# A change to a kernel

A Trainium2 kernel in raw Bass. Each change is traced through the code before it is run; then its result is given, and at the end why.

## The inputs

From the reference program:

~~~python
kernel_name = 'mk_macaron_d1_jaxref_r8_0fcd1f'
~~~

The reference program's inputs, by name, type and shape:

~~~text
L0_attn_u: float32 [8, 512, 128]
L0_attn_W_in: float32 [772, 128]
L0_attn_conv_w: float32 [512, 1, 4]
L0_attn_conv_b: float32 [512]
L0_attn_dt_bias: float32 [4]
L0_attn_A_log: float32 [4]
L0_attn_D_param: float32 [4]
L0_attn_norm_w: float32 [256]
L0_attn_W_out: float32 [128, 256]
L0_ffn_router_w: float32 [128, 64]
L0_ffn_router_b: float32 [64]
L0_ffn_w1: float32 [64, 128, 32]
L0_ffn_b1: float32 [64, 32]
L0_ffn_w2: float32 [64, 32, 128]
L0_ffn_b2: float32 [64, 128]
L0_ffn_sw1: float32 [2, 128, 256]
L0_ffn_sb1: float32 [2, 256]
L0_ffn_sw2: float32 [2, 256, 128]
L0_ffn_sb2: float32 [2, 128]
~~~

## The kernel

This version passes the check below. Parts that the changes do not touch are left out, as marked.

~~~python
import numpy as np
import concourse.bass as bass
from concourse import mybir
from contextlib import ExitStack
F32 = mybir.dt.float32
F32R = mybir.dt.float32r
ALU = mybir.AluOpType
ACT = mybir.ActivationFunctionType
AX = mybir.AxisListType
P = 128
D = 128
BATCHES, SEQ = 8, 512
TOKENS = BATCHES * SEQ
TILES = TOKENS // P
TPB = SEQ // P
E, HE = 64, 32
ES, HS = 2, 256
TOPK = 8
EPS = 1e-5
ROUTED = E * HE // P
SHARED = ES * HS // P
BLOCKS = ROUTED + SHARED
EPB = P // HE
RING = 4
LAG = 3
DI = 256
NH, HD = 4, 64
NS = 128
ZW = DI
CB = (DI + 2 * NS) // P
TAPS = 4
ORDER = []
for _q in range(SHARED):
    ORDER += [("routed", _q * (ROUTED // SHARED) + _r) for _r in range(ROUTED // SHARED)]
    ORDER.append(("shared", ROUTED + _q))
class Signal:
    def __init__(self, sem, credit):
        self.sem, self.credit = sem, credit
    def at(self, n):
        return n + (1 + self.credit)
def done(signal, n):
    return signal.sem, signal.at(n)
class Signals:
    def __init__(self, nc, ctx, phase, names, credits=()):
        self.all = {}
        for name in names:
            self.all[name] = Signal(ctx.enter_context(nc.semaphore(f"{phase}_{name}")), 0)
        for name, credit in dict(credits).items():
            self.all[name] = Signal(ctx.enter_context(nc.semaphore(f"{phase}_{name}")), credit)
    def __getitem__(self, name):
        return self.all[name]
    def give_credits(self, eng):
        for s in self.all.values():
            if s.credit:
                eng.sem_inc(s.sem, s.credit)
class Tensors:
    pass
N_COLS = BLOCKS + CB + DI // P
N_ROWS = E + 3 * NH
def prepare_phase(nc, m, a):
    with ExitStack() as ctx:
        def sb(name, shape, dt=F32):
            return ctx.enter_context(nc.sbuf_tensor(f"prep_{name}", shape, dt))
# ... lines 64 to 74 left out
        ps = ctx.enter_context(nc.psum_tensor("prep_ps", [P, 8, 512], F32))
# ... lines 76 to 79 left out
        with nc.Block() as block:
# ... lines 81 to 96 left out
            def _(act):
                def rows_in(lo, hi, src):
                    act.dma_start(col_rows[lo:hi, :], src).then_inc(s["small_in"].sem, 16)
                rows_in(0, ROUTED, a["b1"].rearrange("(b e) h -> b (e h)", e=EPB))
                rows_in(ROUTED, BLOCKS, a["sb1"].rearrange("e (b h) -> (e b) h", h=P))
                rows_in(BLOCKS, BLOCKS + CB, a["conv_b"].rearrange("(b p) -> b p", p=P))
                rows_in(BLOCKS + CB, N_COLS, a["norm_w"].rearrange("(b p) -> b p", p=P))
                def vals_in(lo, hi, src):
                    act.dma_start(row_vals[0:1, lo:hi], src.rearrange("(a n) -> a n", a=1)
                                  ).then_inc(s["small_in"].sem, 16)
# ... lines 107 to 119 left out
                act.wait_ge(s["cols_ps"].sem, 1)
                nc.scalar.activation(m.cols[:, :], ps[:, 0, 0:N_COLS], ACT.Copy).then_inc(s["cols"].sem, 1)
                act.wait_ge(s["rows_ps"].sem, 1)
                nc.scalar.activation(m.rows[:, :], ps[:, 1, 0:N_ROWS], ACT.Copy).then_inc(s["rows"].sem, 1)
                act.wait_ge(s["rows"].sem, 1)
                nc.scalar.activation(m.a_neg[:, :], m.rows[:, E + NH:E + 2 * NH], ACT.Exp
                                     ).then_inc(s["exp_a"].sem, 1)
                act.wait_ge(s["z_ps"].sem, 1)
                nc.scalar.activation(m.wz_hi[:, :], ps[:, 2, 0:ZW + NH], ACT.Copy).then_inc(s["z_hi"].sem, 1)
                act.wait_ge(s["taps_ps"].sem, 1)
                nc.scalar.activation(m.wc_hi[:, :], ps[:, 3:3 + CB, :], ACT.Copy
                                     ).then_inc(s["taps_hi"].sem, 1)
                act.wait_ge(s["w2_in"].sem, 32)
                nc.scalar.activation(m.w2_hi[:, :], w2_raw[:, :], ACT.Copy).then_inc(s["w2_hi"].sem, 1)
                act.wait_ge(s["w1_in"].sem, 32)
                nc.scalar.activation(m.w1_hi[:, :], w1_raw[:, :], ACT.Copy).then_inc(s["w1_hi"].sem, 1)
            @block.gpsimd
            def _(pool):
                nc.gpsimd.memset(m.b2q[:, :], 0.0).then_inc(s["b2q_zeroed"].sem, 1)
                nc.gpsimd.memset(m.minus_half[:, :], -0.5)
                nc.gpsimd.memset(m.ones[:, :], 1.0).then_inc(s["zeroed"].sem, 1)
                pool.wait_ge(s["zeroed"].sem, 1)
                nc.gpsimd.affine_select(out=m.ident[:, :], in_=m.ones[:, :], compare_op=ALU.is_equal,
                                        fill=0.0, base=0, pattern=[[-1, P]], channel_multiplier=1
# ... lines 144 to 147 left out
                nc.gpsimd.affine_select(out=m.after[:, :], in_=m.ones[:, :], compare_op=ALU.is_gt,
                                        fill=0.0, base=0, pattern=[[-1, P]], channel_multiplier=1
                                        ).then_inc(s["consts"].sem, 1)
                pool.wait_ge(s["b2q_zeroed"].sem, 1)
                b2_v = a["b2"].rearrange("(j q) d -> q j d", q=4)
                for q in range(4):
# ... lines 154 to 182 left out
            def _(dve):
# ... lines 184 to 200 left out
                for b in range(DI // P):
                    c = BLOCKS + CB + b
                    nc.vector.tensor_scalar(m.wout[:, b, :], ps[:, 7, b * P:(b + 1) * P],
                                            m.cols[:, c:c + 1], None, ALU.mult)
                dve.wait_ge(s["sb2_ps"].sem, 1)
                nc.vector.tensor_scalar(m.half_sb2[:, :], ps[:, 0, 0:1], 0.5, None, ALU.mult)
                dve.wait_ge(s["w2_hi"].sem, 1)
                nc.vector.tensor_tensor(m.w2_lo[:, :], w2_raw[:, :], m.w2_hi[:, :].bitcast(F32), ALU.subtract)
                dve.wait_ge(s["w1_hi"].sem, 1)
                nc.vector.tensor_tensor(m.w1_lo[:, :], w1_raw[:, :], m.w1_hi[:, :].bitcast(F32), ALU.subtract)
SLOTS = 2 * BLOCKS
TAIL = LAG + 2
FILLS = 2 + CB
FILL_AT = [6, 7, 9, 12, 15, 18]
TILE_SLOTS = 4
AT = dict(stats=0, moments=1, xn=2, xnT=4, xT_lo=5, dt=6, neg_abs=7,
          r_stats=2, r_moments=3, r_xn0=5, r_xn1=6, r_xnT0=7, r_xnT1=8, logits=10, peak=11, exp=12,
          top=13, rest=14, cwq0=16, cwq1=15, xn_hi1=17, cwT1=19, xn_hi0=22, cwT0=26,
          softplus=13, time=14, sums=15, seg_rhs=[15, 15, 16, 16], seg=[16, 17, 18, 18], seg_exp=18,
          pre=20, mix=21, main=22, y=23, state_dec=21, yT=25, out=27,
          ffn_y0=BLOCKS + LAG, ffn_y1=2 * BLOCKS + LAG)
USES_A = [f"fill{f}" for f in range(FILLS)] + ["state0", "state1", "out0", "state2", "out1", "out2", "out3"]
USES_C = ["seg0", "seg2", "tok0", "tok1", "yT0", "tok2", "yT1", "tok3", "yT2", "yT3"]
USES_D = ["seg1", "seg3", "y0", "y1", "y2", "y3"]
USES_B = [("xnT", "ssm"), ("dt", "ssm"), ("r_xnT0", "router0"), ("r_xnT1", "router1"), ("logits", "router"),
          ("sums", "ssm"), ("cwT1", "router1"), ("ffn_yT0", "ffn0"), ("cwT0", "router0"), ("ffn_yT1", "ffn1")]
def parts(i):
    p = {"ssm": 0 <= i < BATCHES, "router0": i + 2 < BATCHES, "router1": i >= 1,
         "ffn0": 0 <= i + 1 < BATCHES, "ffn1": i >= 1}
    p["router"] = p["router0"] or p["router1"]
    return p
def counts(i):
    p = parts(i)
    ffns = p["ffn0"] + p["ffn1"]
    return {"blocks": ffns * BLOCKS, "gates": ffns * ROUTED, "runs": ffns,
            "a": p["ssm"] * len(USES_A), "b": sum(p[part] for _, part in USES_B),
            "c": p["ssm"] * len(USES_C), "d": p["ssm"] * len(USES_D)}
class Iteration:
    def __init__(self, eng, like, i=None):
        self.i = like if i is None else i
        self.like, self.has = like, parts(like)
        self.sides = [side for side in range(2) if self.has[f"router{side}"]]
        self.uses_b = [name for name, part in USES_B if self.has[part]]
        def before(kind):
            size, count = counts(like)[kind], sum(counts(k)[kind] for k in range(-2, like))
            return count if i is None else eng.snap(i * size + (count - like * size))
        self.blocks, self.gates, self.runs = before("blocks"), before("gates"), before("runs")
        self.before_a, self.before_b = before("a"), before("b")
        self.before_c, self.before_d = before("c"), before("d")
    def block(self, n):
        if 0 <= n < 2 * BLOCKS and self.has[f"ffn{n // BLOCKS}"]:
            side = n // BLOCKS
            return n % BLOCKS, self.blocks + (n if self.has["ffn0"] else n - BLOCKS), side
        return None
    def gate(self, n):
        k, _, side = self.block(n)
        before = ROUTED if side and self.has["ffn0"] else 0
        return self.gates + (before + sum(kind == "routed" for kind, _ in ORDER[:k + 1]) - 1)
    def run(self, side):
        return self.runs + (1 if side and self.has["ffn0"] else 0)
    def last_block(self, side):
        return self.blocks + (BLOCKS * (1 + (side and self.has["ffn0"])) - 1)
    def ffn_batch(self, side):
        return self.i - 1 if side else self.i + 1
    def router_batch(self, side):
        return self.i - 1 if side else self.i + 2
    def ffn1_before(self):
        return self.runs - (2 if self.like > 1 else 1)
    def ssm_tile(self, t):
        return self.i * TPB + t
    def a(self, name):
        return self.before_a + USES_A.index(name)
    def b(self, name):
        return self.before_b + self.uses_b.index(name)
    def c(self, name):
        return self.before_c + USES_C.index(name)
    def d(self, name):
        return self.before_d + USES_D.index(name)
def main_phase(nc, m, out):
    with ExitStack() as ctx:
        def sb(name, shape, dt=F32):
            return ctx.enter_context(nc.sbuf_tensor(name, shape, dt))
        def bank(name):
            return ctx.enter_context(nc.psum_tensor(name, [P, 512], F32))
        xn_hi, xn_lo = sb("xn_hi", [P, 2, SEQ], F32R), sb("xn_lo", [P, 2, SEQ], F32R)
        weights = sb("weights", [P, 2, SEQ])
        hidden = sb("hidden", [P, RING, SEQ])
        hid_hi, hid_lo = sb("hid_hi", [P, RING, SEQ], F32R), sb("hid_lo", [P, RING, SEQ], F32R)
        ffn_y = sb("ffn_y", [P, SEQ])
        r_stats = sb("r_stats", [P, 2 * TPB, 6])
        r_moments = sb("r_moments", [P, 2 * TPB, 2])
# ... lines 292 to 295 left out
        logits = sb("logits_sb", [P, 2 * TPB, E])
        peak = sb("peak", [P, 2 * TPB])
# ... lines 298 to 304 left out
        stats = sb("stats", [P, TPB, 6])
        moments = sb("moments", [P, TPB, 2])
        var_eps = sb("var_eps", [P, TPB])
        rstd = sb("rstd", [P, TPB])
        xn = sb("xn", [P, TPB, D])
        xT_hi, xT_lo = sb("xT_hi", [P, pad + SEQ], F32R), sb("xT_lo", [P, pad + SEQ], F32R)
        gate = sb("gate", [P, TPB, DI])
        chan = sb("chan", [P, CB, SEQ])
        dt_raw = sb("dt_raw", [P, TPB * NH])
        neg_abs, exp_na, u = sb("neg_abs", [P, TPB * NH]), sb("exp_na", [P, TPB * NH]), sb("u", [P, TPB * NH])
# ... lines 315 to 322 left out
        tok = sb("tok", [P, 2, DI + NS + P])
        dx, dx_after = sb("dx", [P, 2, DI]), sb("dx_after", [P, 2, DI])
        skip, y_in, y = sb("skip", [P, 2, DI]), sb("y_in", [P, DI]), sb("y", [P, 2, DI])
        square = sb("square", [P, DI])
        sum_sq, mean_sq, inv_rms = sb("sum_sq", [P, TPB]), sb("mean_sq", [P, TPB]), sb("inv_rms", [P, TPB])
        yT = sb("yT", [P, 2, DI])
        state, state_dec = sb("state", [P, 2, DI]), sb("state_dec", [P, DI])
        up_ps = [bank("up0_ps"), bank("up1_ps")]
        acc_ps, cw_ps = bank("acc_ps"), bank("cw_ps")
        a_ps, b_ps, c_ps, d_ps = bank("a_ps"), bank("b_ps"), bank("c_ps"), bank("d_ps")
        s = Signals(nc, ctx, "main", [
            "dve_held", "pool_held",
            "zeroed", "up_ready", "hi_ready", "shuffled", "stored",
            "a_ready", "b_ready", "c_ready", "d_ready",
            "r_stats", "r_moments", "r_var", "r_rstd", "r_xn0", "r_xn1", "xn_hi0", "xn_hi1",
            "xn_lo0", "xn_lo1", "weights0", "weights1",
            "logits", "peak", "shifted", "probs", "top", "rest", "top_sum", "top_inv", "top_probs",
            "cwq0", "cwq1",
            "stats", "moments", "var_eps", "rstd", "xn", "xT_hi",
            "neg_abs", "exp_na", "ln_u", "u", "u_inv", "u_fix", "ln1p", "dt", "dA", "dt_after",
            "seg_rhs", "dx", "dx_after", "skip", "cb_mask", "mix", "state", "y_sum", "yg", "state_dec",
            "mean_sq", "inv_rms", "x_updated"],
            {"silu_done": 2, "gated": 1, "lo_ready": RING, "down_done": RING, "ffn_y": 1,
             "a_read": 1, "b_read": 1, "c_read": 1, "d_read": 1, "sum_sq": 1})
        out_v = out.rearrange("b (t p) d -> b p t d", p=P)
        def heads(ap):
            return ap.unsqueeze(2).to_broadcast([P, NH, HD])
        def by_head(ap):
            return ap.rearrange("p (h d) -> p h d", h=NH)
        def x_of(b, t):
            return m.x[:, bass.ds(b * SEQ + t * D, D)]
        def x_batch(b):
            return m.x[:, bass.ds(b * SEQ, SEQ)]
        def tiles_of(it):
            return slice(it.sides[0] * TPB, (it.sides[-1] + 1) * TPB)
        def tile_at(n, at):
            t, odd = divmod(n - at, TILE_SLOTS)
            return t if not odd and 0 <= t < TPB else None
        def iterations(eng, step):
            def run(it, prev):
                for n in range(SLOTS):
                    if prev and n < TAIL:
                        step(prev, SLOTS + n)
                    step(it, n)
            first, last = 2, BATCHES - 3
            prev = None
            for i in range(-2, first):
                it = Iteration(eng, i)
                run(it, prev)
                prev = it
            with eng.Fori(first, last + 1) as i:
                run(Iteration(eng, first, i), Iteration(eng, first, i - 1))
            prev = Iteration(eng, last)
            for i in range(last + 1, BATCHES + 1):
                it = Iteration(eng, i)
                run(it, prev)
                prev = it
            for n in range(TAIL):
                step(prev, SLOTS + n)
        with nc.Block() as block:
            @block.sync
            def _(sp):
                def step(it, n):
                    if n == AT["ffn_y1"] + 1 and it.has["ffn1"]:
                        sp.wait_ge(*done(s["x_updated"], it.run(1)))
                        sp.dma_start(out_v[it.ffn_batch(1)], x_batch(it.ffn_batch(1)).rearrange(
                            "p (t d) -> p t d", d=D)).then_inc(s["stored"].sem, 16)
                iterations(sp, step)
                sp.wait_ge(s["stored"].sem, 16 * BATCHES)
            @block.tensor
            def _(pe):
                def up(it, n):
                    k, i, side = it.block(n)
                    j = ORDER[k][1]
                    wh, wl = m.w1_hi[:, j * P:(j + 1) * P], m.w1_lo[:, j * P:(j + 1) * P]
                    if k == 0:
                        pe.wait_ge(*done(s[f"xn_lo{side}"], it.ffn_batch(side)))
                    pe.wait_ge(*done(s["silu_done"], i - 2))
                    o = up_ps[n % 2][:, :]
                    nc.tensor.matmul(o, wh, xn_hi[:, side, :], start=True, stop=False)
                    nc.tensor.matmul(o, wh, xn_lo[:, side, :], start=False, stop=False)
                    nc.tensor.matmul(o, wl, xn_hi[:, side, :], start=False, stop=True
                                     ).then_inc(s["up_ready"].sem, 1)
                def down(it, n):
                    k, i, side = it.block(n)
                    j = ORDER[k][1]
                    wh, wl = m.w2_hi[:, j * P:(j + 1) * P], m.w2_lo[:, j * P:(j + 1) * P]
                    if k == 0:
                        pe.wait_ge(*done(s[f"weights{side}"], it.ffn_batch(side)))
                        pe.wait_ge(*done(s["ffn_y"], it.run(side) - 1))
                        nc.tensor.matmul(acc_ps[:, :], m.b2q[:, :], weights[:, side, :],
                                         start=True, stop=False)
                    pe.wait_ge(*done(s["lo_ready"], i))
                    nc.tensor.matmul(acc_ps[:, :], wh, hid_hi[:, n % RING, :], start=False, stop=False)
                    nc.tensor.matmul(acc_ps[:, :], wh, hid_lo[:, n % RING, :], start=False, stop=False)
                    nc.tensor.matmul(acc_ps[:, :], wl, hid_hi[:, n % RING, :], start=False,
                                     stop=k == BLOCKS - 1).then_inc(s["down_done"].sem, 1)
                def bank_b(it, name):
                    pe.wait_ge(*done(s["b_read"], it.b(name) - 1))
                def transposed(o, tiles, sem):
                    for t, tile in enumerate(tiles):
                        last = nc.tensor.transpose(o[:, t * P:(t + 1) * P], tile, m.ident[:, :])
                    last.then_inc(sem, 1)
                def router(it, n):
                    for side in it.sides:
# ... lines 428 to 462 left out
                def ssm(it, n):
                    b = it.i
                    if n == AT["xnT"]:
                        bank_b(it, "xnT")
                        pe.wait_ge(*done(s["xn"], b))
                        transposed(b_ps, [xn[:, t, :] for t in range(TPB)], s["b_ready"].sem)
                    if n == AT["dt"]:
# ... lines 470 to 544 left out
                def step(it, n):
                    if it.block(n):
                        up(it, n)
                    if it.has["ssm"]:
                        ssm(it, n)
                    router(it, n)
                    for side in range(2):
                        if n == AT[f"ffn_y{side}"] + 1 and it.has[f"ffn{side}"]:
                            bank_b(it, f"ffn_yT{side}")
                            pe.wait_ge(*done(s["ffn_y"], it.run(side)))
                            transposed(b_ps, [ffn_y[:, t * P:(t + 1) * P] for t in range(TPB)],
                                       s["b_ready"].sem)
                    if it.block(n - LAG):
                        down(it, n - LAG)
                iterations(pe, step)
            @block.scalar
            def _(act):
                def exps(it):
                    nc.scalar.preload_act_table_set("natural_log_exp_and_others")
                    if it.sides:
                        r = tiles_of(it)
                        act.wait_ge(*done(s["shifted"], it.i + 2))
                        nc.scalar.activation(probs[:, r, :], logits[:, r, :], ACT.Exp
                                             ).then_inc(s["probs"].sem, 1)
                    if it.has["ssm"]:
                        act.wait_ge(*done(s["neg_abs"], it.i))
                        nc.scalar.activation(exp_na[:, :], neg_abs[:, :], ACT.Exp).then_inc(s["exp_na"].sem, 1)
                        act.wait_ge(*done(s["exp_na"], it.i))
                        nc.scalar.activation(ln_u[:, :], exp_na[:, :], ACT.Ln, bias=1.0
                                             ).then_inc(s["ln_u"].sem, 1)
                    if it.has["ffn0"] or it.has["ssm"]:
                        nc.scalar.preload_act_table(ACT.Silu)
                def decays(it):
                    nc.scalar.preload_act_table(ACT.Exp)
                    act.wait_ge(*done(s["b_ready"], it.b("sums")))
                    nc.scalar.activation(decay[:, :, :, :].rearrange("p i t h -> p (i t h)"),
                                         b_ps[:, 0:3 * TPB * NH], ACT.Exp).then_inc(s["b_read"].sem, 1)
                    for t in range(TPB):
                        bank, ready, read, use = ((d_ps, s["d_ready"], s["d_read"], it.d) if t % 2 else
                                                  (c_ps, s["c_ready"], s["c_read"], it.c))
                        act.wait_ge(*done(ready, use(f"seg{t}")))
                        nc.scalar.activation(seg[:, t, :, :].rearrange("p h t -> p (h t)"), bank[:, :],
                                             ACT.Exp).then_inc(read.sem, 1)
                    nc.scalar.preload_act_table(ACT.Silu)
# ... lines 589 to 605 left out
                def ssm(it, n):
                    if n == AT["xnT"]:
                        act.wait_ge(*done(s["b_ready"], it.b("xnT")))
                        nc.scalar.activation(xT_hi[:, pad:], b_ps[:, :], ACT.Copy).then_inc(s["xT_hi"].sem, 1)
                    for f in range(FILLS):
                        if n == FILL_AT[f]:
                            act.wait_ge(*done(s["a_ready"], it.a(f"fill{f}")))
                            if f < 2:
                                nc.scalar.activation(gate[:, 2 * f:2 * f + 2, :].rearrange("p t c -> p (t c)"),
                                                     a_ps[:, :], ACT.Silu).then_inc(s["a_read"].sem, 1)
                            else:
                                c = BLOCKS + f - 2
                                nc.scalar.activation(chan[:, f - 2, :], a_ps[:, :], ACT.Silu,
                                                     bias=m.cols[:, c:c + 1]).then_inc(s["a_read"].sem, 1)
                    t = tile_at(n, AT["pre"])
                    if t is not None:
                        if t >= 2:
                            act.wait_ge(*done(s["skip"], it.ssm_tile(t - 2)))
                        act.wait_ge(*done(s["c_ready"], it.c(f"tok{t}")))
                        nc.scalar.activation(tok[:, t % 2, :], c_ps[:, :], ACT.Copy).then_inc(s["c_read"].sem, 1)
                    t = tile_at(n, AT["yT"])
                    if t is not None:
                        act.wait_ge(*done(s["sum_sq"], it.ssm_tile(t - 1)))
                        act.wait_ge(*done(s["c_ready"], it.c(f"yT{t}")))
                        nc.scalar.activation(yT[:, t % 2, :], c_ps[:, 0:DI], ACT.Copy
                                             ).then_inc(s["c_read"].sem, 1)
                        nc.scalar.activation(square[:, :], y[:, t % 2, :], ACT.Square,
                                             accum_out=sum_sq[:, t:t + 1]).then_inc(s["sum_sq"].sem, 1)
                def step(it, n):
                    for side in range(2):
                        if n == AT[f"ffn_y{side}"] and it.has[f"ffn{side}"]:
                            act.wait_ge(*done(s["down_done"], it.last_block(side)))
                            nc.scalar.activation(ffn_y[:, :], acc_ps[:, :], ACT.Identity,
                                                 bias=m.half_sb2[:, 0:1], scale=0.5).then_inc(s["ffn_y"].sem, 1)
                    if it.block(n):
                        k, i, _ = it.block(n)
                        j = ORDER[k][1]
                        act.wait_ge(*done(s["lo_ready"], i - RING))
                        act.wait_ge(*done(s["up_ready"], i))
                        nc.scalar.activation(hidden[:, n % RING, :], up_ps[n % 2][:, :], ACT.Silu,
                                             bias=m.cols[:, j:j + 1]).then_inc(s["silu_done"].sem, 1)
                    if it.block(n - 1):
                        k, i, _ = it.block(n - 1)
                        if ORDER[k][0] == "routed":
                            act.wait_ge(*done(s["gated"], it.gate(n - 1)))
                        else:
                            act.wait_ge(*done(s["silu_done"], i))
                        act.wait_ge(*done(s["down_done"], i - RING))
                        nc.scalar.activation(hid_hi[:, (n - 1) % RING, :], hidden[:, (n - 1) % RING, :],
                                             ACT.Copy).then_inc(s["hi_ready"].sem, 1)
                    if n == AT["exp"]:
                        exps(it)
                    if n == AT["seg_exp"] and it.has["ssm"]:
                        decays(it)
                    if it.has["ssm"]:
                        ssm(it, n)
                    router(it, n)
                iterations(act, step)
            @block.vector
            def _(dve):
                def aggregate(stats, moments, tiles, stats_done, moments_done, n):
                    dve.wait_ge(*done(stats_done, n))
                    dve.sem_inc(s["dve_held"].sem, 1)
                    for t in tiles:
                        last = nc.vector.bn_aggr(moments[:, t, :], stats[:, t, :])
                    last.then_inc(moments_done.sem, 1)
                def normed(out_of, x, moments, rstd, tiles, sem):
                    for t, tile in enumerate(tiles):
                        last = nc.vector.tensor_scalar(out_of(t), x(t), moments[:, tile, 0:1],
                                                       rstd[:, tile:tile + 1], ALU.subtract, ALU.mult)
                    last.then_inc(sem, 1)
                def router(it, n):
                    r = tiles_of(it)
                    run = it.i + 2
                    if n == AT["r_stats"]:
                        if it.has["router1"]:
                            dve.wait_ge(*done(s["a_read"], it.i * len(USES_A) - 1))
                        for side in it.sides:
                            for t in range(TPB):
                                last = nc.vector.bn_stats(r_stats[:, side * TPB + t, :],
                                                          x_of(it.router_batch(side), t))
                        last.then_inc(s["r_stats"].sem, 1)
                    if n == AT["r_moments"]:
                        aggregate(r_stats, r_moments, range(r.start, r.stop), s["r_stats"], s["r_moments"], run)
# ... lines 690 to 696 left out
                    if n == AT["logits"]:
                        dve.wait_ge(*done(s["b_ready"], it.b("logits")))
                        nc.vector.tensor_tensor(
                            logits[:, r, :],
# ... lines 701 to 703 left out
                    if n == AT["peak"]:
                        dve.wait_ge(*done(s["b_read"], it.b("logits")))
                        nc.vector.tensor_reduce(peak[:, r], logits[:, r, :], AX.X, ALU.max
                                                ).then_inc(s["peak"].sem, 1)
                    if n == AT["top"]:
                        dve.wait_ge(*done(s["probs"], run))
# ... lines 710 to 723 left out
                def softplus(b):
                    dve.wait_ge(*done(s["exp_na"], b))
                    nc.vector.tensor_scalar(u[:, :], exp_na[:, :], 1.0, None, ALU.add
                                            ).then_inc(s["u"].sem, 1)
                    dve.wait_ge(*done(s["u"], b))
                    nc.vector.scalar_tensor_tensor(u_err[:, :], u[:, :], 1.0, exp_na[:, :],
                                                   ALU.subtract, ALU.subtract)
                    nc.vector.reciprocal(u_inv[:, :], u[:, :]).then_inc(s["u_inv"].sem, 1)
                    dve.wait_ge(*done(s["u_inv"], b))
                    nc.vector.tensor_tensor(u_err[:, :], u_err[:, :], u_inv[:, :], ALU.mult
                                            ).then_inc(s["u_fix"].sem, 1)
                def time_steps(b):
# ... lines 736 to 740 left out
                    nc.vector.scalar_tensor_tensor(dt[:, :, :].rearrange("p t h -> p (t h)"),
                                                   dt_raw[:, :], 0.0, ln_u[:, :], ALU.max, ALU.add
                                                   ).then_inc(s["dt"].sem, 1)
                    dve.wait_ge(*done(s["dt"], b))
                    nc.vector.tensor_tensor(dA[:, :, :], dt[:, :, :],
                                            m.a_neg[:, :].unsqueeze(1).to_broadcast([P, TPB, NH]), ALU.mult
                                            ).then_inc(s["dA"].sem, 1)
                def ssm(it, n):
                    b = it.i
                    if n == AT["stats"]:
                        dve.wait_ge(*done(s["x_updated"], it.ffn1_before()))
                        for t in range(TPB):
                            last = nc.vector.bn_stats(stats[:, t, :], x_of(b, t))
                        last.then_inc(s["stats"].sem, 1)
                    if n == AT["moments"]:
                        aggregate(stats, moments, range(TPB), s["stats"], s["moments"], b)
# ... lines 757 to 759 left out
                               s["xn"].sem)
                    if n == AT["xT_lo"]:
                        dve.wait_ge(*done(s["xT_hi"], b))
                        nc.vector.tensor_tensor(xT_lo[:, pad:], b_ps[:, :], xT_hi[:, pad:].bitcast(F32),
                                                ALU.subtract).then_inc(s["b_read"].sem, 1)
                    if n == AT["dt"]:
                        dve.wait_ge(*done(s["b_ready"], it.b("dt")))
                        nc.vector.tensor_tensor(
                            dt_raw[:, :].rearrange("p (t h) -> p t h", h=NH),
# ... lines 769 to 771 left out
                    if n == AT["neg_abs"]:
                        dve.wait_ge(*done(s["b_read"], it.b("dt")))
                        nc.vector.scalar_tensor_tensor(neg_abs[:, :], dt_raw[:, :], -1.0, dt_raw[:, :],
                                                       ALU.mult, ALU.min).then_inc(s["neg_abs"].sem, 1)
                    if n == AT["softplus"]:
                        softplus(b)
# ... lines 778 to 811 left out
                def y_of(it, t):
# ... lines 813 to 816 left out
                                                heads(decay[:, 0, t, :]), ALU.mult)
                    dve.wait_ge(*done(s["skip"], it.ssm_tile(t)))
                    nc.vector.tensor_tensor(y[:, t % 2, :], skip[:, t % 2, :], d_ps[:, 0:DI], ALU.add
                                            ).then_inc(s["d_read"].sem, 1)
                    dve.wait_ge(*done(s["d_read"], it.d(f"y{t}")))
                    if t:
                        nc.vector.tensor_tensor(y[:, t % 2, :], y[:, t % 2, :], y_in[:, :], ALU.add
                                                ).then_inc(s["y_sum"].sem, 1)
                        dve.wait_ge(*done(s["y_sum"], b * (TPB - 1) + (t - 1)))
                    nc.vector.tensor_tensor(y[:, t % 2, :], y[:, t % 2, :], gate[:, t, :], ALU.mult
                                            ).then_inc(s["yg"].sem, 1)
                def step(it, n):
                    routed = it.block(n) and ORDER[it.block(n)[0]][0] == "routed"
                    if routed:
                        k, i, side = it.block(n)
                        if k == 0:
                            dve.wait_ge(*done(s[f"weights{side}"], it.ffn_batch(side)))
                        dve.wait_ge(*done(s["gated"], it.gate(n) - 1))
                        dve.sem_inc(s["dve_held"].sem, 1)
                        nc.vector.stream_shuffle(cw_ps[:, :], weights[:, side, :], [ORDER[k][1]] * 32
                                                 ).then_inc(s["shuffled"].sem, 1)
                    if it.has["ssm"]:
                        ssm(it, n)
                    if it.sides:
                        router(it, n)
                    for side in range(2):
                        if n == AT[f"ffn_y{side}"] + 1 and it.has[f"ffn{side}"]:
                            dve.wait_ge(*done(s["b_ready"], it.b(f"ffn_yT{side}")))
                            nc.vector.tensor_tensor(x_batch(it.ffn_batch(side)), b_ps[:, :],
                                                    x_batch(it.ffn_batch(side)), ALU.add
                                                    ).then_inc(s["x_updated"].sem, 1)
                            dve.wait_ge(*done(s["x_updated"], it.run(side)))
                            dve.sem_inc(s["b_read"].sem, 1)
                    if routed:
                        dve.wait_ge(*done(s["shuffled"], it.gate(n)))
                        dve.wait_ge(*done(s["silu_done"], i))
                        nc.vector.tensor_tensor(hidden[:, n % RING, :], hidden[:, n % RING, :], cw_ps[:, :],
                                                ALU.mult).then_inc(s["gated"].sem, 1)
                iterations(dve, step)
            @block.gpsimd
            def _(pool):
                s.give_credits(pool)
                nc.gpsimd.memset(xT_hi[:, 0:pad].bitcast(F32), 0.0)
                nc.gpsimd.memset(xT_lo[:, 0:pad].bitcast(F32), 0.0)
                nc.gpsimd.memset(cwq[:, :, :, :], 0.0).then_inc(s["zeroed"].sem, 1)
                pool.wait_ge(s["zeroed"].sem, 1)
                def inverse_root(var, moments, out, tiles, moments_done, var_done, out_done, n):
                    pool.wait_ge(*done(moments_done, n))
                    pool.sem_inc(s["pool_held"].sem, 1)
                    nc.gpsimd.tensor_scalar(var[:, tiles], moments[:, tiles, 1], 1.0, EPS, ALU.mult, ALU.add
                                            ).then_inc(var_done.sem, 1)
                    pool.wait_ge(*done(var_done, n))
                    nc.gpsimd.tensor_tensor(out[:, tiles], var[:, tiles], m.minus_half[:, tiles], ALU.pow
                                            ).then_inc(out_done.sem, 1)
                def router(it, n):
# ... lines 872 to 874 left out
                    if n == AT["peak"]:
                        pool.wait_ge(*done(s["peak"], run))
                        nc.gpsimd.tensor_tensor(logits[:, r, :], logits[:, r, :],
                                                peak[:, r].unsqueeze(2).to_broadcast([P, r.stop - r.start, E]),
                                                ALU.subtract).then_inc(s["shifted"].sem, 1)
                    if n == AT["rest"]:
                        pool.wait_ge(*done(s["rest"], run))
                        nc.gpsimd.tensor_tensor(probs[:, r, :], probs[:, r, :], rest[:, r, :], ALU.subtract
                                                ).then_inc(s["top_probs"].sem, 1)
                    for side in it.sides:
                        if n == AT[f"cwq{side}"]:
                            pool.wait_ge(*done(s["top_inv"], run))
                            pool.wait_ge(*done(s["top_probs"], run))
                            for t in range(side * TPB, (side + 1) * TPB):
                                last = nc.gpsimd.tensor_tensor(
# ... lines 890 to 892 left out
                        if n == AT[f"xn_hi{side}"]:
                            pool.wait_ge(*done(s[f"xn_hi{side}"], it.router_batch(side)))
                            nc.gpsimd.tensor_tensor(xn_lo[:, side, :], r_xT[:, side, :],
                                                    xn_hi[:, side, :].bitcast(F32), ALU.subtract
                                                    ).then_inc(s[f"xn_lo{side}"].sem, 1)
                def ssm(it, n):
                    b = it.i
                    if n == AT["moments"]:
                        inverse_root(var_eps, moments, rstd, slice(0, TPB), s["moments"], s["var_eps"],
                                     s["rstd"], b)
                    for t in range(TPB):
                        if n == AT["seg_rhs"][t]:
                            pool.wait_ge(*done(s["dA"], b))
                            nc.gpsimd.tensor_tensor(seg_rhs[:, t, :, :],
                                                    dA[:, t, :].unsqueeze(2).to_broadcast([P, NH, P]),
                                                    m.upto[:, :].unsqueeze(1).to_broadcast([P, NH, P]),
                                                    ALU.mult).then_inc(s["seg_rhs"].sem, 1)
                    if n == AT["seg_exp"] + 1:
                        pool.wait_ge(*done(s["b_read"], it.b("sums")))
                        nc.gpsimd.tensor_tensor(dt_after[:, :, :], dt[:, :, :], decay[:, 1, :, :], ALU.mult
                                                ).then_inc(s["dt_after"].sem, 1)
                    t = tile_at(n, AT["pre"])
                    if t is not None:
                        x_tok = by_head(tok[:, t % 2, 0:DI])
                        pool.wait_ge(*done(s["dt_after"], b))
                        pool.wait_ge(*done(s["c_read"], it.c(f"tok{t}")))
                        if t < TPB - 1:
                            nc.gpsimd.tensor_tensor(by_head(dx_after[:, t % 2, :]), x_tok,
                                                    heads(dt_after[:, t, :]), ALU.mult
                                                    ).then_inc(s["dx_after"].sem, 1)
                        nc.gpsimd.tensor_tensor(by_head(dx[:, t % 2, :]), x_tok, heads(dt[:, t, :]), ALU.mult
                                                ).then_inc(s["dx"].sem, 1)
                        nc.gpsimd.tensor_tensor(by_head(skip[:, t % 2, :]), x_tok,
                                                heads(m.rows[:, E + 2 * NH:E + 3 * NH]), ALU.mult
                                                ).then_inc(s["skip"].sem, 1)
                    t = tile_at(n, AT["state_dec"])
                    if t is not None and 1 <= t < TPB - 1:
                        pool.wait_ge(*done(s["state"], b * (TPB - 1) + (t - 1)))
                        nc.gpsimd.tensor_tensor(by_head(state_dec[:, :]), by_head(state[:, (t - 1) % 2, :]),
                                                heads(decay[:, 2, t, :]), ALU.mult
                                                ).then_inc(s["state_dec"].sem, 1)
                    t = tile_at(n, AT["yT"])
                    if t is not None:
                        i = slice(t, t + 1)
                        pool.wait_ge(*done(s["sum_sq"], it.ssm_tile(t)))
                        pool.sem_inc(s["pool_held"].sem, 1)
                        nc.gpsimd.tensor_scalar(mean_sq[:, i], sum_sq[:, i], 1.0 / DI, EPS, ALU.mult, ALU.add
                                                ).then_inc(s["mean_sq"].sem, 1)
                        pool.wait_ge(*done(s["mean_sq"], it.ssm_tile(t)))
                        nc.gpsimd.tensor_tensor(inv_rms[:, i], mean_sq[:, i], m.minus_half[:, 0:1], ALU.pow
                                                ).then_inc(s["inv_rms"].sem, 1)
                def step(it, n):
                    if it.block(n - 1):
                        _, i, _ = it.block(n - 1)
                        pool.wait_ge(*done(s["hi_ready"], i))
                        nc.gpsimd.tensor_tensor(hid_lo[:, (n - 1) % RING, :], hidden[:, (n - 1) % RING, :],
                                                hid_hi[:, (n - 1) % RING, :].bitcast(F32), ALU.subtract
                                                ).then_inc(s["lo_ready"].sem, 1)
                    if it.has["ssm"]:
                        ssm(it, n)
                    if it.sides:
                        router(it, n)
                iterations(pool, step)
def program(nc, arrays, out):
    with ExitStack() as ctx:
        m = Tensors()
        def sb(name, shape, dt=F32):
            return ctx.enter_context(nc.sbuf_tensor(name, shape, dt))
        m.x = sb("x_res", [P, TOKENS // P * D])
        m.w1_hi, m.w1_lo = sb("w1_hi", [P, BLOCKS * P], F32R), sb("w1_lo", [P, BLOCKS * P], F32R)
        m.w2_hi, m.w2_lo = sb("w2_hi", [P, BLOCKS * P], F32R), sb("w2_lo", [P, BLOCKS * P], F32R)
        m.wz_hi, m.wz_lo = sb("wz_hi", [P, ZW + NH], F32R), sb("wz_lo", [P, ZW + NH], F32R)
        m.wc_hi = sb("wc_hi", [P, CB * TAPS * P], F32R)
# ... lines 966 to 973 left out
        m.ident, m.upto, m.after = sb("ident", [P, P]), sb("upto", [P, P]), sb("after", [P, P])
# ... lines 975 to 977 left out
_NAMES = {"L0_attn_u": "u", "L0_attn_W_in": "W_in", "L0_attn_conv_w": "conv_w", "L0_attn_conv_b": "conv_b",
# ... lines 979 to 983 left out
def kernel(**inputs):
# ... lines 985 to 990 left out
    for name, short in _NAMES.items():
        arr = _np.ascontiguousarray(inputs[name])
        arrays[f"in_{short}"] = arr
        aps[short] = nc.dram_tensor(f"in_{short}", arr.shape, _mybir.dt.from_np(arr.dtype),
                                    kind="ExternalInput").ap()
    out = nc.dram_tensor("out_x", (BATCHES, SEQ, D), _mybir.dt.float32, kind="ExternalOutput").ap()
# ... lines 997 to 1000 left out
~~~

## The check

Each version is built for the chip and then run in the instruction-level simulator with its race detector on. The run must end, and the outputs must be finite and agree with the reference within bounds. A version can fail by a data race, a semaphore race, a deadlock, NaN or inf, wrong values, a read of memory that it has not written, or a refusal by the build. The simulator fills memory that was never written with NaN and refuses most reads of bytes that still belong to an earlier tile.

## Change 1, to the kernel above

~~~diff
--- before.py
+++ after.py
@@ -21,8 +21,8 @@
 SHARED = ES * HS // P
 BLOCKS = ROUTED + SHARED
 EPB = P // HE
-RING = 4
-LAG = 3
+RING = 5
+LAG = 4
 DI = 256
 NH, HD = 4, 64
 NS = 128
@@ -211,10 +211,10 @@
 SLOTS = 2 * BLOCKS
 TAIL = LAG + 2
 FILLS = 2 + CB
-FILL_AT = [6, 7, 9, 12, 15, 18]
+FILL_AT = [7, 8, 9, 12, 15, 18]
 TILE_SLOTS = 4
-AT = dict(stats=0, moments=1, xn=2, xnT=4, xT_lo=5, dt=6, neg_abs=7,
-          r_stats=2, r_moments=3, r_xn0=5, r_xn1=6, r_xnT0=7, r_xnT1=8, logits=10, peak=11, exp=12,
+AT = dict(stats=0, moments=1, xn=2, xnT=5, xT_lo=6, dt=7, neg_abs=8,
+          r_stats=2, r_moments=3, r_xn0=5, r_xn1=6, r_xnT0=8, r_xnT1=9, logits=10, peak=11, exp=12,
           top=13, rest=14, cwq0=16, cwq1=15, xn_hi1=17, cwT1=19, xn_hi0=22, cwT0=26,
           softplus=13, time=14, sums=15, seg_rhs=[15, 15, 16, 16], seg=[16, 17, 18, 18], seg_exp=18,
           pre=20, mix=21, main=22, y=23, state_dec=21, yT=25, out=27,
@@ -232,7 +232,7 @@
 def counts(i):
     p = parts(i)
     ffns = p["ffn0"] + p["ffn1"]
-    return {"blocks": ffns * BLOCKS, "gates": ffns * ROUTED, "runs": ffns,
+    return {"blocks": ffns * BLOCKS, "gates": ffns * ROUTED, "shared": ffns * SHARED, "runs": ffns,
             "a": p["ssm"] * len(USES_A), "b": sum(p[part] for _, part in USES_B),
             "c": p["ssm"] * len(USES_C), "d": p["ssm"] * len(USES_D)}
 class Iteration:
@@ -244,7 +244,8 @@
         def before(kind):
             size, count = counts(like)[kind], sum(counts(k)[kind] for k in range(-2, like))
             return count if i is None else eng.snap(i * size + (count - like * size))
-        self.blocks, self.gates, self.runs = before("blocks"), before("gates"), before("runs")
+        self.blocks, self.runs = before("blocks"), before("runs")
+        self.gates, self.before_shared = before("gates"), before("shared")
         self.before_a, self.before_b = before("a"), before("b")
         self.before_c, self.before_d = before("c"), before("d")
     def block(self, n):
@@ -255,7 +256,11 @@
     def gate(self, n):
         k, _, side = self.block(n)
         before = ROUTED if side and self.has["ffn0"] else 0
-        return self.gates + (before + sum(kind == "routed" for kind, _ in ORDER[:k + 1]) - 1)
+        return self.gates + (before + sum(kind == "routed" for kind, _ in ORDER[:k]))
+    def shared(self, n):
+        k, _, side = self.block(n)
+        before = SHARED if side and self.has["ffn0"] else 0
+        return self.before_shared + (before + sum(kind == "shared" for kind, _ in ORDER[:k]))
     def run(self, side):
         return self.runs + (1 if side and self.has["ffn0"] else 0)
     def last_block(self, side):
@@ -332,7 +337,7 @@
         a_ps, b_ps, c_ps, d_ps = bank("a_ps"), bank("b_ps"), bank("c_ps"), bank("d_ps")
         s = Signals(nc, ctx, "main", [
             "dve_held", "pool_held",
-            "zeroed", "up_ready", "hi_ready", "shuffled", "stored",
+            "zeroed", "up_ready", "hi_routed", "hi_shared", "shuffled", "stored",
             "a_ready", "b_ready", "c_ready", "d_ready",
             "r_stats", "r_moments", "r_var", "r_rstd", "r_xn0", "r_xn1", "xn_hi0", "xn_hi1",
             "xn_lo0", "xn_lo1", "weights0", "weights1",
@@ -342,7 +347,7 @@
             "neg_abs", "exp_na", "ln_u", "u", "u_inv", "u_fix", "ln1p", "dt", "dA", "dt_after",
             "seg_rhs", "dx", "dx_after", "skip", "cb_mask", "mix", "state", "y_sum", "yg", "state_dec",
             "mean_sq", "inv_rms", "x_updated"],
-            {"silu_done": 2, "gated": 1, "lo_ready": RING, "down_done": RING, "ffn_y": 1,
+            {"silu_done": 2, "gated": 1, "lo_routed": ROUTED, "lo_shared": SHARED, "down_done": RING, "ffn_y": 1,
              "a_read": 1, "b_read": 1, "c_read": 1, "d_read": 1, "sum_sq": 1})
         out_v = out.rearrange("b (t p) d -> b p t d", p=P)
         def heads(ap):
@@ -358,6 +363,23 @@
         def tile_at(n, at):
             t, odd = divmod(n - at, TILE_SLOTS)
             return t if not odd and 0 <= t < TPB else None
+        def routed(it, n):
+            return it.block(n) is not None and ORDER[it.block(n)[0]][0] == "routed"
+        def part(name, it, n):
+            if routed(it, n):
+                return done(s[name + "_routed"], it.gate(n))
+            return done(s[name + "_shared"], it.shared(n))
+        def in_ring_before(name, it, n):
+            if ORDER[(n - RING) % BLOCKS][0] == "routed":
+                k = sum(kind == "routed" for kind, _ in ORDER[:n % BLOCKS])
+                back = sum(ORDER[(n - r) % BLOCKS][0] == "routed" for r in range(1, RING + 1))
+                side = n // BLOCKS
+                first = it.gates + (ROUTED if side and it.has["ffn0"] else 0)
+                return done(s[name + "_routed"], first + (k - back))
+            k = sum(kind == "shared" for kind, _ in ORDER[:n % BLOCKS])
+            back = sum(ORDER[(n - r) % BLOCKS][0] == "shared" for r in range(1, RING + 1))
+            first = it.before_shared + (SHARED if n // BLOCKS and it.has["ffn0"] else 0)
+            return done(s[name + "_shared"], first + (k - back))
         def iterations(eng, step):
             def run(it, prev):
                 for n in range(SLOTS):
@@ -412,7 +434,7 @@
                         pe.wait_ge(*done(s["ffn_y"], it.run(side) - 1))
                         nc.tensor.matmul(acc_ps[:, :], m.b2q[:, :], weights[:, side, :],
                                          start=True, stop=False)
-                    pe.wait_ge(*done(s["lo_ready"], i))
+                    pe.wait_ge(*part("lo", it, n))
                     nc.tensor.matmul(acc_ps[:, :], wh, hid_hi[:, n % RING, :], start=False, stop=False)
                     nc.tensor.matmul(acc_ps[:, :], wh, hid_lo[:, n % RING, :], start=False, stop=False)
                     nc.tensor.matmul(acc_ps[:, :], wl, hid_hi[:, n % RING, :], start=False,
@@ -640,7 +662,7 @@
                     if it.block(n):
                         k, i, _ = it.block(n)
                         j = ORDER[k][1]
-                        act.wait_ge(*done(s["lo_ready"], i - RING))
+                        act.wait_ge(*in_ring_before("lo", it, n))
                         act.wait_ge(*done(s["up_ready"], i))
                         nc.scalar.activation(hidden[:, n % RING, :], up_ps[n % 2][:, :], ACT.Silu,
                                              bias=m.cols[:, j:j + 1]).then_inc(s["silu_done"].sem, 1)
@@ -652,7 +674,8 @@
                             act.wait_ge(*done(s["silu_done"], i))
                         act.wait_ge(*done(s["down_done"], i - RING))
                         nc.scalar.activation(hid_hi[:, (n - 1) % RING, :], hidden[:, (n - 1) % RING, :],
-                                             ACT.Copy).then_inc(s["hi_ready"].sem, 1)
+                                             ACT.Copy).then_inc(
+                                                 s["hi_routed" if routed(it, n - 1) else "hi_shared"].sem, 1)
                     if n == AT["exp"]:
                         exps(it)
                     if n == AT["seg_exp"] and it.has["ssm"]:
@@ -826,8 +849,7 @@
                     nc.vector.tensor_tensor(y[:, t % 2, :], y[:, t % 2, :], gate[:, t, :], ALU.mult
                                             ).then_inc(s["yg"].sem, 1)
                 def step(it, n):
-                    routed = it.block(n) and ORDER[it.block(n)[0]][0] == "routed"
-                    if routed:
+                    if routed(it, n):
                         k, i, side = it.block(n)
                         if k == 0:
                             dve.wait_ge(*done(s[f"weights{side}"], it.ffn_batch(side)))
@@ -847,7 +869,12 @@
                                                     ).then_inc(s["x_updated"].sem, 1)
                             dve.wait_ge(*done(s["x_updated"], it.run(side)))
                             dve.sem_inc(s["b_read"].sem, 1)
-                    if routed:
+                    if it.block(n - 1) and not routed(it, n - 1):
+                        dve.wait_ge(*part("hi", it, n - 1))
+                        nc.vector.tensor_tensor(hid_lo[:, (n - 1) % RING, :], hidden[:, (n - 1) % RING, :],
+                                                hid_hi[:, (n - 1) % RING, :].bitcast(F32), ALU.subtract
+                                                ).then_inc(s["lo_shared"].sem, 1)
+                    if routed(it, n):
                         dve.wait_ge(*done(s["shuffled"], it.gate(n)))
                         dve.wait_ge(*done(s["silu_done"], i))
                         nc.vector.tensor_tensor(hidden[:, n % RING, :], hidden[:, n % RING, :], cw_ps[:, :],
@@ -942,12 +969,11 @@
                         nc.gpsimd.tensor_tensor(inv_rms[:, i], mean_sq[:, i], m.minus_half[:, 0:1], ALU.pow
                                                 ).then_inc(s["inv_rms"].sem, 1)
                 def step(it, n):
-                    if it.block(n - 1):
-                        _, i, _ = it.block(n - 1)
-                        pool.wait_ge(*done(s["hi_ready"], i))
+                    if routed(it, n - 1):
+                        pool.wait_ge(*part("hi", it, n - 1))
                         nc.gpsimd.tensor_tensor(hid_lo[:, (n - 1) % RING, :], hidden[:, (n - 1) % RING, :],
                                                 hid_hi[:, (n - 1) % RING, :].bitcast(F32), ALU.subtract
-                                                ).then_inc(s["lo_ready"].sem, 1)
+                                                ).then_inc(s["lo_routed"].sem, 1)
                     if it.has["ssm"]:
                         ssm(it, n)
                     if it.sides:
~~~

### Trace

1. Hunks in order.
   - RING goes 4→5 and LAG 3→4. This resizes `hidden`, `hid_hi`, `hid_lo` and shifts `down`, TAIL and `ffn_y0/1`.
   - FILL_AT's first two entries, `xnT`, `xT_lo`, `dt`, `neg_abs`, `r_xnT0` and `r_xnT1` each move one slot later (banks A and B).
   - `counts` gains "shared", and Iteration gains `before_shared` and `shared(n)`. `gate(n)` is rewritten.
   - `hi_ready` splits into `hi_routed`/`hi_shared`. `lo_ready` splits into `lo_routed` (credit 16) and `lo_shared` (credit 4).
   - Helpers `routed`, `part` and `in_ring_before` are added.
   - PE `down`, ACT's Silu and ACT's hi copy use the split signals.
   - DVE computes `hid_lo` for shared blocks, and Pool keeps only the routed ones.

2. Constants. ROUTED = 64*32/128 = 16, SHARED = 2*256/128 = 4, BLOCKS = 20, SLOTS = 40. ORDER is four routed then one shared, so shared blocks sit at k = 4, 9, 14, 19. Since 20 % 5 = 0, `n % RING` continues across runs even when an iteration has only one side. Slot 4 always holds a shared block and slots 0–3 always hold routed ones.

3. Does the rewritten `gate` shift? For routed k, `ORDER[:k+1]` counted minus one equals `ORDER[:k]` counted. k=0 gives 0, k=5 gives 4, k=18 gives 15. The values are the same. It is used for routed blocks only: `part`, the ACT branch on "routed" and DVE under `routed(it, n)` all test first.

4. Does `in_ring_before` name block n-5?
   - Routed n: any five predecessors contain one shared block, so `back` = 4. n=0 gives first-4, which is gate 12 of the previous run, block 15. n=5 gives first+4-4, which is gate 0, block 0. n=23 is k=3, giving first+3-4, the last gate (15) of the first run, block 18. That is right.
   - Shared n: `back` = 1. n=4 gives first-1, the previous run's block 19. n=9 gives first+0, block 4.
   - First trips: gate -4 gives at = -4+17 = 13, met by 16 credits. Shared -1 gives at = 4, met by 4 credits. Gate 0 needs 17, so it requires a real increment.

5. Side and tail indices. For i = -1 and 0 only ffn0 exists; for i = 7 and 8 only ffn1. In the latter `has["ffn0"]` is false, so no 16 or 4 is added. In the loop `before("shared")` uses the same affine form, size 8 per iteration. `like` = 2 is steady, and counts(1) already equals it, so i-1 is correct. `step(prev, 40)` handles block 39: shared index 4+3 = 7. That closes.

6. Could mixed increments meet a wait on `lo_shared`? Pool gives 4 credits and DVE adds ones. DVE's first increment needs `hi_shared`, which ACT posts only after Silu(4), which itself waited `lo_shared` >= 4. Only Pool's credit can meet that, so credit precedes every DVE increment. `lo_routed` is credited and incremented by Pool alone. `hi_routed` and `hi_shared` come from ACT alone. No ambiguity follows.

7. Races on the ring.
   - `hidden[4]`: ACT Silu writes; the hi copy waits `silu_done`; DVE's subtract waits `part("hi", it, n - 1)`. The next Silu in slot 4 waits `lo_shared` of n-5.
   - `hid_hi[4]` is rewritten after `down_done` i-5, and `down` had waited lo.
   - `hid_lo[4]` is rewritten by DVE after `hi_shared`, which follows that same `down_done` wait; PE's reads are therefore finished.
   - Routed slots: Pool's subtract waits `hi_routed`, which follows `gated`. Silu waits `lo_routed` of n-5. PE waits the matching lo per block.
   - All closed by semaphores on completing instructions, without relying on queue order between engines.

8. Operand legality: `nc.vector.tensor_tensor(hid_lo[...], hidden[...], hid_hi[...].bitcast(F32), ALU.subtract)` has all SBUF operands from partition 0, so the quadrant hang in the Trainium skill's Vector engine page does not apply. DVE already writes an F32R target this way in `xT_lo`. Pool drops shared work only.

9. Can DVE's new wait close a cycle? DVE step n waits hi(n-1) from ACT step n. ACT first needs lo(n-5) and up(n); `up(n)` opens PE step n and needs silu(n-2) plus PE step n-1. PE step n-1 runs `down(n-5)`, needing lo(n-5), produced in step n-4.
   - At n=5: ACT's hi(4) precedes its `xnT` work, and down_done(-1) is credit or old.
   - At n=20: up(20) needs xn_lo1, Pool step 17.
   - At n=25: DVE first waits ffn_yT0 from PE step 25, which needs ACT's `ffn_y` at step 24, which needs down(19) at PE step 23. Then hi(24) at ACT step 25, before its yT work.
   - Shared hi waits `silu_done`, not `gated`, so DVE's later gate at step n is not needed. No printed wait points forward.

10. Accumulator turnover. ffn0's last down is at step 23, evacuation at 24, and the next k=0 down at PE step 24 waits `ffn_y`. ffn1's last is 43, evacuation 44, next down at step 4 = prev step 44. The `ffn_y` buffer: the write at 44 waits down_done(39), issued after the transposes at 25.

11. Tail: TAIL = 6 gives prev steps 40–45, and `ffn_y1+1` = 45 is the last, so transpose, update and store all run. In step 45 no `tile_at` use exists, since at most 27+12 = 39.

12. Bank B order. Prev ffn_yT1 is at 45, that is slot 5, and prev is stepped first, so it precedes `xnT` at 5. Then dt 7, r_xnT0 8, r_xnT1 9, logits 10, sums 15, cwT1 19, ffn_yT0 25, cwT0 26: this is the USES_B order. DVE reads bank B for `xT_lo` at 6 before dt at 7; `neg_abs` at 8 waits `b_read`. Fills at 7, 8, 9 keep USES_A order. The bodies of router and the PE's ssm are partly left out.

13. Python scope. DVE's former local `routed` is gone, so the helper is not shadowed; `i` survives the `for side` loop. All printed users of `hi_ready` and `lo_ready` are replaced.

14. Space: three buffers grow 2 KiB each per partition, 6 KiB. Allocation lines are left out, so the total cannot be formed; it is the main residual doubt. PSUM is unchanged.

15. Forecast: no fault was met. The riskiest new access is DVE's `hid_lo` write in slot 4 beside PE's earlier reads. It is closed by `act.wait_ge(*done(s["down_done"], i - RING))` ahead of `hi_shared`. A pass is expected, with SBUF space as the remaining risk.

Verdict before the run: it passes the check (chance of passing: 80 in 100).

### Result

The version passed the check.

## Why change 1 passed

A near version deadlocked:

~~~text
DeadlockException: Deadlock detected!
simulate(): machine quiescent with 7 timeline(s) still parked — deadlock:
  Core 0: PE waits for ACT, ACT waits for PE.
  The program has branches, so an instruction said to be still to come may never run.
  Core 0: PE is stuck at I-1445 (RegisterAlu, just before kernel.py:424): main_b_read (Sem193) is 24 and must be >= 25. ACT I-4079 (Activation, kernel.py:594) would add 1, but comes 23 instructions after I-4037, where ACT is stuck; 29 more instructions would add to it.
[cut]
~~~

From that version to this one (the hunks that bear on the fault; 12 others are left out):

~~~diff
--- before.py
+++ after.py
@@ -212,8 +212,8 @@
 TAIL = LAG + 2
 FILLS = 2 + CB
-FILL_AT = [6, 7, 9, 12, 15, 18]
+FILL_AT = [7, 8, 9, 12, 15, 18]
 TILE_SLOTS = 4
-AT = dict(stats=0, moments=1, xn=2, xnT=4, xT_lo=5, dt=6, neg_abs=7,
-          r_stats=2, r_moments=3, r_xn0=5, r_xn1=6, r_xnT0=7, r_xnT1=8, logits=10, peak=11, exp=12,
+AT = dict(stats=0, moments=1, xn=2, xnT=5, xT_lo=6, dt=7, neg_abs=8,
+          r_stats=2, r_moments=3, r_xn0=5, r_xn1=6, r_xnT0=8, r_xnT1=9, logits=10, peak=11, exp=12,
           top=13, rest=14, cwq0=16, cwq1=15, xn_hi1=17, cwT1=19, xn_hi0=22, cwT0=26,
           softplus=13, time=14, sums=15, seg_rhs=[15, 15, 16, 16], seg=[16, 17, 18, 18], seg_exp=18,
~~~

Raising `LAG` from 3 to 4 moves `ffn_y1=2*BLOCKS+LAG` from 43 to 44. The previous iteration's `ffn_yT1` transpose then runs at step 45, slot 5 of the next iteration. `USES_B` numbers that use last, directly before the next `xnT`, and `bank_b` makes PE wait for the preceding use's `b_read`. PE must therefore reach `ffn_yT1` no later than `xnT`. `xnT=5` keeps this: at n = 5 `step(prev, SLOTS + n)` runs before `step(it, n)`. The old kernel had both in slot 4, in the same order.

The near version had the longer lag with `xnT=4`. Bank B uses for iterations -2, -1, 0 and 1 number 3, 4, 7 and 10, together 24. Iteration 2's `xnT` is use 24 and waits for read 23, which with one credit means 25. That is the message: `main_b_read` "is 24 and must be >= 25". Iteration 1's `ffn_yT1`, read 23, lay one slot later in PE's own queue. The ACT increment the message names, at `kernel.py:594`, likely lies in the left-out lines 589 to 605 after `decays`, 23 instructions past the place where ACT is stuck; ACT is likely held at its `xnT` wait on `b_ready`.

The rule comes from the code: uses of a bank must be issued in the order in which they are numbered.

On a chip. No chip run of this version is shown, and a pass in the simulator leaves that open.

The trace in hindsight. The forecast was right. Step 12 decided it: `ffn_yT1` "at 45, that is slot 5", prev stepped first, `xnT` at 5. Recounted: `ffn_y0` 24, last down of ffn1 43, and TAIL 6 giving steps 40 to 45. Step 15 names the `hid_lo` write as the riskiest access, while the near version broke on bank B order. Step 14 rested on left-out allocations; the build settles that the extra 6 KiB fits. Step 12 left the partly unprinted bodies of router and the PE's ssm open; the run met no deadlock there.

To carry over. When a pipeline lag grows, recompute the slot of every late use of a shared bank and compare it, previous iteration first, with the next iteration's early uses in the order the counting list numbers them.
